# A change to a kernel

A Trainium2 kernel in raw Bass. Each change is traced through the code before it is run; then its result is given, and at the end why.

## The kernel

This version passes the check below. Parts that the changes do not touch are left out, as marked.

~~~python
from contextlib import ExitStack
import concourse.bass as bass
from concourse import mybir
P = 128
F32 = mybir.dt.float32
BF16 = mybir.dt.bfloat16
I32 = mybir.dt.int32
ALU = mybir.AluOpType
ACT = mybir.ActivationFunctionType
AX = mybir.AxisListType
LN_EPS = 1e-5
GT = 4
CREDIT = 2
LEAD = 4
RING = 6
MEAN, RSTD, SCALE, TOKEN, ROW = 128, 129, 130, 131, 132
def nth(g, last=None):
    if isinstance(g, int):
        g = max(g if last is None else min(g, last), -CREDIT)
    return g + 1 + CREDIT
def attention_moe(nc, x, ctx_in, g_xattn, g_ffn, Wq, bq, Wk, bk, Wv, bv, Wr, br, W1, W2, out):
    B, S, D = x.shape
    KD = ctx_in.shape[2]
    KA = KD + 1
    E, _, F = W1.shape
    N = B * S
    TILES = N // P
    NG = TILES // GT
    FC = F // P
    FFN_TILES = (N + E * (P - 1)) // P
    REGION = N + P
    SPARE = FFN_TILES - TILES
    STATS1 = [(0, 1), (1, 2)] + [(g, g + 2) for g in range(2, NG, 2)]
    LOOPS = FFN_TILES // RING
    TW = RING + 2
    TABLE = LOOPS * RING + TW
    FIRST_GROUPS, FIRST_LOOPS = NG - 3, 2
    FIRST_TILES = FIRST_LOOPS * RING
    LATER = TABLE - FIRST_TILES
    assert FIRST_GROUPS * GT * P - E * (P - 1) > (FIRST_TILES - 1) * P
    assert D == P and S == 64 and KD == 64 and GT * P == 512 and NG % 2 == 0 and NG > LEAD and F == 512
    assert (E - 1) * REGION // P < 256
    assert ROW == D + 4 and SPARE < E
    scratch = nc.dram_tensor("scratch", (E * REGION + SPARE * P, ROW), F32, kind="Internal").ap()
    x_tok = x.rearrange("b s d -> (b s) d").rearrange("(t p) d -> p t d", p=P)
    ctx_tok = ctx_in.rearrange("b s d -> (b s) d").rearrange("(t p) d -> p t d", p=P)
    out_tok = out.rearrange("b s d -> (b s) d")
    with ExitStack() as stack:
        def sb(name, shape, dt=F32):
            return stack.enter_context(nc.sbuf_tensor(name, shape, dt))
        def sem(name):
            return stack.enter_context(nc.semaphore(name))
# ... lines 53 to 66 left out
        before = sb("before", [P, P], BF16)
# ... lines 68 to 70 left out
        region_part = sb("region_part", [P, GT, E], BF16)
        region_of = sb("region_of", [1, E])
# ... lines 73 to 111 left out
        pad_rows = sb("pad_rows", [P, ROW])
        multiples = sb("multiples", [1, E, TILES + 1])
        tile_no = sb("tile_no", [1, LATER, E])
        tile_row = sb("tile_row", [1, LATER])
        ones_e = sb("ones_e", [1, E])
        expert = sb("expert", [1, LATER])
        weights_at = sb("weights_at", [1, TABLE], I32)
        tile_at = sb("tile_at", [1, TABLE], I32)
# ... lines 120 to 127 left out
        end_capped = sb("end_capped", [1, E + 1])
        taken = sb("taken", [1, E + 1])
        taken_step = sb("taken_step", [1, E])
        region_step = sb("region_step", [1, E])
        later_row = sb("later_row", [1, LATER])
        counts = sb("counts", [1, E])
        pad_at = sb("pad_at", [1, E], I32)
        full = sb("full", [1, E, TILES])
        n_tiles = sb("n_tiles", [1, E])
        left = sb("left", [1, E])
        end_tile = sb("end_tile", [1, E])
        passed = sb("passed", [1, LATER, E])
        row_step = sb("row_step", [1, E])
        moved = sb("moved", [1, LATER, E])
        moved_rows = sb("moved_rows", [1, LATER])
        tok = [sb(f"tok_{i}", [P, ROW]) for i in range(RING + FIRST_TILES)]
# ... lines 144 to 147 left out
        bank_xT = stack.enter_context(nc.psum_tensor("bank_xT", [P, 512], F32))
        bank_r = stack.enter_context(nc.psum_tensor("bank_r", [P, 512], F32))
        bank_q = stack.enter_context(nc.psum_tensor("bank_q", [P, 512], F32))
        bank_s = stack.enter_context(nc.psum_tensor("bank_s", [P, 512], F32))
        bank_p = stack.enter_context(nc.psum_tensor("bank_p", [P, 512], F32))
        bank_m = stack.enter_context(nc.psum_tensor("bank_m", [P, 512], F32))
        banks_o = stack.enter_context(nc.psum_tensor("banks_o", [P, 2, 512], F32))
        s_ps = bank_s[:, 0:GT * S].rearrange("p (t k) -> p t k", t=GT)
        lg_ps = bank_r[:, 0:GT * E].rearrange("p (t e) -> p t e", t=GT)
        pf_ps = bank_r[:, GT * E:2 * GT * E].rearrange("p (t e) -> p t e", t=GT)
        last_lg_ps = bank_s[:, 0:GT * E].rearrange("p (t e) -> p t e", t=GT)
        first_cnt_ps, cnt_ps = bank_q[:, 0:E], bank_s[:, 0:E]
        o_ps = banks_o[:, :, 0:2 * (D + 1)].rearrange("p b (t c) -> p b t c", c=D + 1)
        wT_ps, wkT_ps = bank_p[:, 0:D], bank_p[:, D:D + KA]
        wqk_ps, bqk_ps, wr_mean_ps = bank_m[:, 0:KA], bank_m[0:KA, KA:KA + 1], bank_r[:, 0:E]
        tT_ps = [bank_xT[:, 0:P], bank_m[:, 0:P]]
        h_ps = [bank_q, bank_p]
        y_ps = [banks_o[:, 0, 0:D], banks_o[:, 1, 0:D]]
# ... lines 166 to 175 left out
        def stages(*names):
            return [sem(n) for n in names]
# ... lines 178 to 187 left out
        first_scattered, scattered = sem("first_scattered"), sem("scattered")
        bn1, bn2, aggregated, max_done, sums_done, scaled_done, routing, recip_done, place_done = (
            sem("bn1"), sem("bn2"), sem("aggregated"), sem("max_done"), sem("sums_done"), sem("scaled_done"),
            sem("routing"), sem("recip_done"), sem("place_done"))
        ROUTING = 7
        eps1, pow1 = sem("eps1"), sem("pow1")
        wait_over, spare_written = sem("wait_over"), sem("spare_written")
        first_counts_done, first_table_ready = sem("first_counts_done"), sem("first_table_ready")
        counts_done, counts_copied, pad_at_ready, table_step, table_ready, pads_written = (
            sem("counts_done"), sem("counts_copied"), sem("pad_at_ready"), sem("table_step"),
            sem("table_ready"), sem("pads_written"))
        pads_ready = sem("pads_ready")
        tok_in = [sem(f"tok_in{i}") for i in range(RING + FIRST_TILES)]
        tok_out = [sem(f"tok_out{i}") for i in range(RING + FIRST_TILES)]
        ffn_dve = tokn_ready, toknT_copied, y_added = stages("tokn_ready", "toknT_copied", "y_added")
        ffn_pe = toknT_done, h_done, y_done = stages("toknT_done", "h_done", "y_done")
        gelu_done, w1_copied = sem("gelu_done"), sem("w1_copied")
        def steps(eng, body, tail):
            for k in range(LEAD):
                body(k, k // 2, k % 2)
            with eng.Fori(LEAD // 2, NG // 2) as i:
                for u in (0, 1):
                    body(i * 2 + u, i, u)
            body(NG, NG // 2, 0)
            tail()
        def x_of(g, t):
            return x_all[:, bass.ds(g * (GT * D) + t * D, D)]
        def live(k, lag):
            return not isinstance(k, int) or 0 <= k - lag < NG
        def tiles(eng, body, iteration=None):
            for j in range(FIRST_TILES):
                if iteration and j % RING == 0:
                    iteration(j // RING)
                body(j, j // RING, j % RING)
            with eng.Fori(FIRST_LOOPS, LOOPS) as i:
                if iteration:
                    iteration(i)
                for u in range(RING):
                    body(i * RING + u, i, u)
            if iteration:
                iteration(LOOPS)
            for j in range(LOOPS * RING, FFN_TILES):
                body(j, LOOPS, j % RING)
        def is_first(i):
            return isinstance(i, int) and i < FIRST_LOOPS
        def slot(i, u):
            return RING + i * RING + u if is_first(i) else u
        def uses(i):
            return 1 if is_first(i) else i - (FIRST_LOOPS - 1)
        def give_credit(eng, sems):
            for s in sems:
                eng.sem_inc(s, CREDIT)
        def wait_apart(eng, s, count):
            eng.wait_ge(s, count)
            eng.sem_inc(wait_over, 1)
        block = stack.enter_context(nc.Block())
        @block.sync
        def _(sp):
            def load_x(i):
                g0, g1 = STATS1[i]
                sp.dma_start(x_all[:, g0 * GT * D:g1 * GT * D].rearrange("p (t d) -> p t d", d=D),
                             x_tok[:, g0 * GT:g1 * GT, :]).then_inc(x_in[i], 16)
            def load_ctx(g, p):
                sp.dma_start(ctx_sb[p][:, :, 0:KD], ctx_tok[:, bass.ds(g * GT, GT), :]).then_inc(ctx_in_sem[p], 16)
            def load_expert(e):
                sp.dma_start(w1_sb[:, bass.ds(e * F, F)], W1.rearrange("e p f -> p e f")[:, bass.ds(e, 1), :]
                             .rearrange("p a f -> p (a f)")).then_inc(expert_w_in, 16)
                sp.dma_start(w2_sb[:, bass.ds(e * F, F)].rearrange("p (c d) -> p c d", d=D),
                             W2.rearrange("e (c p) d -> p (e c) d", p=P)[:, bass.ds(e * FC, FC), :]
                             ).then_inc(expert_w_in, 16)
# ... lines 258 to 278 left out
                for u in (0, 1):
                    g = i * 2 + u
                    sp.wait_ge(mix_done, nth(g - 2))
                    load_ctx(g, u)
                    load_expert(g + (E - NG))
            sp.wait_ge(pads_ready, 1)
            sp.dma_start(scratch[E * REGION:E * REGION + SPARE * P, :].rearrange("(t p) c -> p t c", p=P),
                         pad_rows[:].unsqueeze(1).broadcast_to([P, SPARE, ROW])).then_inc(spare_written, 16)
            at_regs = [sp.alloc_register(f"tile{m}") for m in range(RING)]
            def load_tiles(i, n, again):
                sp.reg_load(at_regs[0:n], tile_at[0:1, bass.ds(i * RING, n)])
                for u, r in enumerate(at_regs[0:n]):
                    at = sp.snap(r, min_val=0, max_val=E * REGION + (SPARE - 1) * P)
                    if again:
                        sp.wait_ge(tok_out[u], uses(i) * 16 - 16)
                    sp.dma_start(tok[slot(i, u)][:], scratch[bass.ds(at, P), :]).then_inc(tok_in[slot(i, u)], 16)
            sp.wait_ge(first_table_ready, 1)
            sp.wait_ge(first_scattered, 16 * GT * FIRST_GROUPS)
            for i in range(FIRST_LOOPS):
                load_tiles(i, RING, False)
            sp.wait_ge(pad_at_ready, 1)
            pad_regs = [sp.alloc_register(f"pad{e}") for e in range(E)]
            sp.reg_load(pad_regs, pad_at[0:1, :])
            for e, reg in enumerate(pad_regs):
                at = sp.snap(reg, min_val=e * REGION, max_val=e * REGION + N)
                sp.dma_start(scratch[bass.ds(at, P), :], pad_rows[:]).then_inc(pads_written, 16)
            sp.wait_ge(table_ready, 1)
            sp.wait_ge(scattered, 16 * GT * (NG - FIRST_GROUPS))
            sp.wait_ge(spare_written, 16)
            sp.wait_ge(pads_written, 16 * E)
            load_tiles(FIRST_LOOPS, RING, False)
            with sp.Fori(FIRST_LOOPS + 1, LOOPS) as i:
                load_tiles(i, RING, True)
            load_tiles(LOOPS, FFN_TILES - LOOPS * RING, True)
            for u in range(RING):
                sp.wait_ge(tok_out[u], 16 * (LOOPS - FIRST_LOOPS + (u < FFN_TILES - LOOPS * RING)))
            for j in range(FIRST_TILES):
                sp.wait_ge(tok_out[RING + j], 16)
        @block.gpsimd
        def _(pool):
# ... lines 319 to 328 left out
            def norm1(i):
                g0, g1 = STATS1[i]
                mean, var = (mv1[:, g0 * GT:g1 * GT, c:c + 1] for c in (0, 1))
                pool.wait_ge(ln1_stats, i + 1)
                nc.gpsimd.tensor_scalar(var, var, LN_EPS, None, ALU.add).then_inc(eps1, 1)
                nc.gpsimd.tensor_scalar(mean, mean, -1.0, None, ALU.mult)
                pool.wait_ge(eps1, i + 1)
                nc.gpsimd.tensor_tensor(var, var, minus_half[:, 0:(g1 - g0) * GT].unsqueeze(2), ALU.pow
                                        ).then_inc(pow1, 1)
                pool.wait_ge(pow1, i + 1)
                nc.gpsimd.tensor_tensor(mean, mean, var, ALU.mult).then_inc(norm1_ready, 1)
            nc.gpsimd.memset(probs[0][:], 0.0)
            nc.gpsimd.memset(probs[1][:], 0.0).then_inc(consts_ready, 1)
            pool.wait_ge(zeroed, 2)
            nc.gpsimd.affine_select(out=before[:], in_=before[:], compare_op=ALU.is_ge, fill=1.0, base=0,
                                    pattern=[[-1, P]], channel_multiplier=1)
            nc.gpsimd.memset(ones_b[:], 1.0)
            nc.gpsimd.memset(so_far[0][:], 0.0)
            nc.gpsimd.iota(region_part[:], [[0, GT], [REGION // P, E]], base=0, channel_multiplier=0,
                           allow_small_or_imprecise_dtypes=True)
            nc.gpsimd.iota(first_wins[:], [[0, GT], [-1, E]], base=E, channel_multiplier=0,
                           allow_small_or_imprecise_dtypes=True).then_inc(consts_ready, 1)
            norm1(0)
            norm1(1)
            nc.gpsimd.iota(rows[:, :, TOKEN:ROW].bitcast(I32), [[P, TILES]], base=0, channel_multiplier=1
                           ).then_inc(ids_ready, 1)
            nc.gpsimd.memset(pad_rows[:, 0:TOKEN], 0.0)
            nc.gpsimd.iota(pad_rows[:, TOKEN:ROW].bitcast(I32), [[0, 1]], base=N,
                           channel_multiplier=0).then_inc(pads_ready, 1)
            norm1(2)
            nc.gpsimd.iota(multiples[:], [[0, E], [P, TILES + 1]], base=0, channel_multiplier=0,
                           allow_small_or_imprecise_dtypes=True)
            norm1(3)
            nc.gpsimd.iota(tile_no[:], [[1, LATER], [0, E]], base=0, channel_multiplier=0,
                           allow_small_or_imprecise_dtypes=True)
            norm1(4)
            nc.gpsimd.iota(tile_row[:], [[P, LATER]], base=0, channel_multiplier=0,
                           allow_small_or_imprecise_dtypes=True)
            nc.gpsimd.iota(region_of[:], [[REGION, E]], base=0, channel_multiplier=0,
                           allow_small_or_imprecise_dtypes=True)
            nc.gpsimd.memset(first_end[:, 0:1], 0.0)
            nc.gpsimd.memset(taken[:, E:E + 1], 0.0)
            nc.gpsimd.memset(ones_e[:], 1.0).then_inc(table_consts, 1)
            def norm2(g):
                mean, var = mv2[g % 2][:, :, 0:1], mv2[g % 2][:, :, 1:2]
                rstd = rows[:, g * GT:(g + 1) * GT, RSTD:SCALE]
                pool.wait_ge(aggregated, g + 1)
                nc.gpsimd.tensor_copy(rows[:, g * GT:(g + 1) * GT, MEAN:RSTD], mean)
                pool.wait_ge(ln2_stats, nth(g))
                nc.gpsimd.tensor_tensor(rstd, var, minus_half[:, 0:GT].unsqueeze(2), ALU.pow).then_inc(rstd2_ready, 1)
            def scatter_rows(g, tiles):
                pool.wait_ge(placed, nth(g))
                for t in tiles:
                    nc.gpsimd.indirect_dma_start(
                        out=scratch, out_offset=bass.IndirectOffsetOnAxis(ap=row_at[:, g * GT + t:g * GT + t + 1], axis=0),
                        in_=rows[:, g * GT + t, :], in_offset=None
                        ).then_inc(first_scattered if g < FIRST_GROUPS else scattered, 16)
            pool.wait_ge(ids_ready, 1)
            norm2(0)
# ... lines 388 to 393 left out
            pool.wait_ge(rstd2_ready, nth(NG - 1))
            scatter_rows(NG - 2, range(GT))
            scatter_rows(NG - 1, range(GT))
            def scatter_tile(j, i, u):
                wait_apart(pool, y_added, nth(j))
                v = slot(i, u)
                nc.gpsimd.indirect_dma_start(
                    out=out_tok, out_offset=bass.IndirectOffsetOnAxis(ap=tok[v][:, TOKEN:ROW].bitcast(I32), axis=0),
                    in_=tok[v][:, 0:D], in_offset=None, bounds_check=N - 1, oob_is_err=False).then_inc(tok_out[v], 16)
            tiles(pool, scatter_tile)
        @block.scalar
        def _(act):
            give_credit(act, by_act)
            act.sem_inc(gelu_done, CREDIT)
# ... lines 408 to 411 left out
            def experts_of(i, n=TW):
                act.reg_load(w_regs[0:n], weights_at[0:1, bass.ds(i * RING, n)])
                w_at[:] = [act.snap(r, min_val=0, max_val=(E - 1) * F) for r in w_regs[0:n]]
            def copy_w1(u):
                nc.scalar.copy(w1_now[u % 2][:], w1_sb[:, bass.ds(w_at[u], F)]).then_inc(w1_copied, 1)
            def evacuate(dst, src, filled, freed, copied, g):
                act.wait_ge(filled, nth(g))
                act.wait_ge(freed, nth(g - 2))
                nc.scalar.copy(dst, src).then_inc(copied, 1)
            def normalise1(g, p):
                last_range = max(i for i, (g0, g1) in enumerate(STATS1) if not isinstance(g, int) or g0 <= g)
                act.wait_ge(norm1_ready, last_range + 1)
                act.wait_ge(xnT_done, nth(g - 2))
                mv_flat = mv1[:].rearrange("p t c -> p (t c)")
                for t in range(GT):
                    def stat(c):
                        return mv_flat[:, bass.ds(g * (GT * 2) + (t * 2 + c), 1)]
                    last = nc.scalar.activation(xn[p][:, t, :], x_of(g, t), ACT.Identity, bias=stat(0), scale=stat(1))
                last.then_inc(xn_ready, 1)
            def copy_qT(g, p):
                act.wait_ge(qT_done, nth(g))
                act.wait_ge(scores_done, nth(g - 2))
                nc.scalar.activation(qT[p][:], bank_q[0:KA, :], ACT.Identity, bias=bqk_sb[:, 0:1]
                                     ).then_inc(qT_copied, 1)
            def copy_probsT(g, p):
                evacuate(probsT[p][:], bank_p[:], probsT_done, mix_done, probsT_copied, g)
            def copy_mixT(g, p):
                evacuate(mixT[p][:], bank_m[0:KA, :], mix_done, attn_done, mixT_copied, g)
            def copy_x2T(g, p):
                evacuate(x2T[p][:], bank_p[:], x2T_done, logits_done, x2T_copied, g)
            def exp_scores(g, p):
                act.wait_ge(shifted_ready, nth(g))
                act.wait_ge(probsT_done, nth(g - 2))
                nc.scalar.activation(probs[p][0:S, :, 0:S], shifted[p][0:S], ACT.Exp)
                nc.scalar.activation(probs[p][S:P, :, S:P], shifted[p][S:P], ACT.Exp).then_inc(probs_ready, 1)
            def exp_logits(g, exp_neg):
                act.wait_ge(logits_ready, nth(g))
                nc.scalar.activation(exp_neg[:], logits[:], ACT.Exp, scale=-1.0).then_inc(exp_ready, 1)
# ... lines 450 to 486 left out
            def gelu(j, i, u):
                act.wait_ge(h_done, nth(j))
                act.wait_ge(y_done, nth(j - 2))
                nc.scalar.activation(hT[u % 2][:], h_ps[u % 2][:], ACT.Gelu).then_inc(gelu_done, 1)
                if isinstance(j, int) and j == FIRST_TILES - 3:
                    act.wait_ge(table_ready, 1)
                    experts_of(FIRST_LOOPS - 1)
                if not isinstance(j, int) or j + 2 < FFN_TILES:
                    copy_w1(u + 2)
            def look_up_experts(i):
                if not isinstance(i, int) or i > 0:
                    experts_of(i, RING if isinstance(i, int) and i == FIRST_LOOPS - 1 else TW)
            tiles(act, gelu, iteration=look_up_experts)
        @block.vector
        def _(dve):
            give_credit(dve, by_dve)
            give_credit(dve, ffn_dve)
            def fold_weights():
                dve.wait_ge(wT_ready, 1)
                nc.vector.tensor_copy(wqT_sb[:], wT_ps)
                nc.vector.tensor_copy(wkT_sb[:], wkT_ps).then_inc(wT_copied, 1)
                dve.wait_ge(folded, 1)
                nc.vector.tensor_copy(wqk_sb[:], wqk_ps).then_inc(folded_copied, 1)
                nc.vector.tensor_copy(bqk_sb[:], bqk_ps).then_inc(folded_copied, 1)
            def scale_weights():
                dve.wait_ge(value_w_in, 32)
                dve.wait_ge(gates_ready, 1)
                nc.vector.tensor_scalar(wvg_sb[:, 0:D], wv_sb[:], tanh_gates[0:KA, 0:1], None, ALU.mult)
                nc.vector.memset(wvg_sb[0:KD, D:D + 1], 0.0)
                nc.vector.memset(wvg_sb[KD:KA, D:D + 1], 1.0).then_inc(wv_ready, 1)
                dve.wait_ge(route_w_in, 32)
                dve.wait_ge(wr_mean_done, 1)
                nc.vector.tensor_tensor(wr_centred[:], wr_sb[:], wr_mean_ps, ALU.subtract).then_inc(wr_ready, 1)
            def layer_stats1(i):
                g0, g1 = STATS1[i]
                dve.wait_ge(x_in[i], 16)
                for t in range(g0 * GT, g1 * GT):
                    last = nc.vector.bn_stats(stats1[:, t, :], x_of(0, t))
                last.then_inc(bn1, 1)
                dve.wait_ge(bn1, i + 1)
                for t in range(g0 * GT, g1 * GT):
                    last = nc.vector.bn_aggr(mv1[:, t, :], stats1[:, t, :])
                last.then_inc(ln1_stats, 1)
            def softmax_shift(g, p):
                dve.wait_ge(scores_done, nth(g))
                nc.vector.tensor_reduce(rowmax[:], s_ps, AX.X, ALU.max).then_inc(max_done, 1)
                dve.wait_ge(max_done, g + 1)
                dve.wait_ge(probs_ready, nth(g - 2))
                nc.vector.tensor_tensor(shifted[p][:], s_ps, rowmax[:].unsqueeze(2).broadcast_to([P, GT, S]),
                                        ALU.subtract).then_inc(shifted_ready, 1)
            def layer_stats2(g, p):
                dve.wait_ge(x2_ready, nth(g))
                for t in range(GT):
                    last = nc.vector.bn_stats(stats2[:, t, :], x2[p][:, t, :])
                last.then_inc(bn2, 1)
            def aggregate_stats2(g, p):
                wait_apart(dve, bn2, g + 1)
                wait_apart(dve, rstd2_ready, nth(g - 2))
                for t in range(GT):
                    last = nc.vector.bn_aggr(mv2[p][:, t, :], stats2[:, t, :])
                last.then_inc(aggregated, 1)
                dve.wait_ge(aggregated, g + 1)
                nc.vector.tensor_scalar(mv2[p][:, :, 1:2], mv2[p][:, :, 1:2], LN_EPS, None, ALU.add
                                        ).then_inc(ln2_stats, 1)
                nc.vector.tensor_copy(rows[:, bass.ds(g * GT, GT), 0:D], x2[p][:])
            def column(g, c):
                return rows[:, bass.ds(g * GT, GT), c:c + 1]
            def route_logits(g, lg_ps=lg_ps):
                wide = [P, GT, E]
                dve.wait_ge(logits_done, nth(g))
                dve.wait_ge(rstd2_ready, nth(g))
                nc.vector.tensor_tensor(scaled[:], lg_ps, column(g, RSTD).broadcast_to(wide), ALU.mult
                                        ).then_inc(scaled_done, 1)
                dve.wait_ge(scaled_done, g + 1)
                dve.wait_ge(exp_ready, nth(g - 1))
                nc.vector.tensor_tensor(logits[:], scaled[:], br_sb[:].unsqueeze(1).broadcast_to(wide), ALU.add
                                        ).then_inc(logits_ready, 1)
            def residual_and_choose(k, u, adds, chooses, copies=(), exp_neg=exp_neg):
                r, g, p = k - 2, k - 3, 1 - u
                wide = [P, GT, E]
                def residual(t):
                    if adds:
                        last = nc.vector.scalar_tensor_tensor(
                            out=x2[u][:, t, :], in0=o_ps[:, t // 2, t % 2, 0:D],
                            scalar=inv_sum[:, t // 2, t % 2, :], in1=x_of(r, t), op0=ALU.mult, op1=ALU.add)
                        if t == GT - 1:
                            last.then_inc(x2_ready, 1)
                    elif t >= GT - len(copies):
                        j = copies[t - GT]
                        copy_transposed(j, j % 2)
                if chooses:
                    dve.wait_ge(exp_ready, nth(g))
                    nc.vector.tensor_scalar(one_plus[:], exp_neg[:], 1.0, None, ALU.add).then_inc(routing, 1)
                    dve.wait_ge(routing, g * ROUTING + 1)
                    nc.vector.tensor_reduce(least[:], one_plus[:], AX.X, ALU.min).then_inc(routing, 1)
                if adds:
                    dve.wait_ge(attn_done, nth(r))
# ... lines 584 to 592 left out
                if chooses:
                    dve.wait_ge(routing, g * ROUTING + 3)
                    nc.vector.tensor_tensor(rank_max[:], is_max[:], first_wins[:], ALU.mult).then_inc(routing, 1)
                residual(1)
                if chooses:
                    dve.wait_ge(routing, g * ROUTING + 4)
                    nc.vector.tensor_reduce(best[:], rank_max[:], AX.X, ALU.max).then_inc(routing, 1)
                residual(2)
                if chooses:
# ... lines 602 to 616 left out
            def place_rows(g, p):
                dve.wait_ge(prefix_done, nth(g))
                nc.vector.tensor_tensor(place_of[:], pf_ps, onehot[p][:], ALU.mult).then_inc(place_done, 1)
                dve.wait_ge(place_done, g + 1)
                with nc.allow_low_precision(reason="whole numbers below 2**24 are exact"):
                    nc.vector.tensor_reduce(row_at[:, bass.ds(g * GT, GT)], place_of[:], AX.X, ALU.add
                                            ).then_inc(placed, 1)
            def body(k, i, u):
                v = 1 - u
# ... lines 626 to 638 left out
            def tail():
# ... lines 640 to 656 left out
                place_rows(NG - 2, 0)
                residual_and_choose(NG + 2, 0, False, True, exp_neg=exp_neg_last)
                copy_transposed(3, 1)
                normalise_tile(4, 0, 4)
                count_taken_tiles()
                dve.wait_ge(counts_done, 1)
                nc.vector.tensor_copy(counts[:], cnt_ps[0:1, :]).then_inc(counts_copied, 1)
                dve.wait_ge(counts_copied, 1)
                nc.vector.tensor_tensor(pad_at[:], counts[:], region_of[:], ALU.add).then_inc(pad_at_ready, 1)
                place_rows(NG - 1, 1)
            table = [0]
            def link(ins):
                table[0] += 1
                ins.then_inc(table_step, 1)
                dve.wait_ge(table_step, table[0])
            def find_first_tiles():
                deep = [1, FIRST_TILES, E]
                dve.wait_ge(table_consts, 1)
                dve.wait_ge(first_counts_done, 1)
                link(nc.vector.tensor_copy(first_counts[:], first_cnt_ps[0:1, :]))
                link(nc.vector.tensor_tensor(first_full[:], first_counts[:].unsqueeze(2).broadcast_to([1, E, FIRST_TILES]),
                                             multiples[:, :, 1:FIRST_TILES + 1], ALU.is_ge))
                link(nc.vector.tensor_reduce(first_n[:], first_full[:], AX.X, ALU.add))
                link(nc.vector.tensor_tensor_scan(first_end[:, 1:E + 1], ones_e[:], first_n[:], 0.0,
                                                  ALU.mult, ALU.add))
                link(nc.vector.tensor_tensor(first_passed[:], first_end[:, 1:E + 1].unsqueeze(1).broadcast_to(deep),
                                             tile_no[:, 0:FIRST_TILES, :], ALU.is_le))
# ... lines 684 to 695 left out
            def count_taken_tiles():
                link(nc.vector.tensor_scalar(end_capped[:], first_end[:], float(FIRST_TILES), None, ALU.min))
                link(nc.vector.tensor_tensor(taken[:, 0:E], end_capped[:, 1:E + 1], end_capped[:, 0:E],
                                             ALU.subtract))
                nc.vector.scalar_tensor_tensor(out=later_row[:], in0=taken[:, 0:1].broadcast_to([1, LATER]),
                                               scalar=float(P), in1=tile_row[:], op0=ALU.mult, op1=ALU.add)
                link(nc.vector.tensor_tensor(taken_step[:], taken[:, 1:E + 1], taken[:, 0:E], ALU.subtract))
                link(nc.vector.tensor_scalar(region_step[:], taken_step[:], float(P), float(REGION),
                                             ALU.mult, ALU.add))
            def find_later_tiles():
                link(nc.vector.tensor_tensor(full[:], counts[:].unsqueeze(2).broadcast_to([1, E, TILES]),
                                             multiples[:, :, 0:TILES], ALU.is_gt))
                link(nc.vector.tensor_reduce(n_tiles[:], full[:], AX.X, ALU.add))
            def sum_tiles():
                link(nc.vector.tensor_tensor(left[:], n_tiles[:], taken[:, 0:E], ALU.subtract))
                nc.vector.scalar_tensor_tensor(out=row_step[:], in0=left[:], scalar=float(-P), in1=region_step[:],
                                               op0=ALU.mult, op1=ALU.add)
                link(nc.vector.tensor_tensor_scan(end_tile[:], ones_e[:], left[:], 0.0, ALU.mult, ALU.add))
            def pass_experts():
                deep = [1, LATER, E]
                link(nc.vector.tensor_tensor(passed[:], end_tile[:].unsqueeze(1).broadcast_to(deep), tile_no[:],
                                             ALU.is_le))
                link(nc.vector.tensor_tensor(moved[:], passed[:], row_step[:].unsqueeze(1).broadcast_to(deep),
                                             ALU.mult))
            def place_later_tiles():
                nc.vector.tensor_reduce(moved_rows[:], moved[:], AX.X, ALU.add)
                link(nc.vector.tensor_reduce(expert[:], passed[:], AX.X, ALU.add))
                nc.vector.tensor_tensor(tile_at[:, FIRST_TILES:TABLE], moved_rows[:], later_row[:], ALU.add)
                nc.vector.tensor_scalar(weights_at[:, FIRST_TILES:TABLE], expert[:], float(E - 1), float(F), ALU.min,
                                        ALU.mult).then_inc(table_ready, 1)
            LATER_TABLE = (find_later_tiles, sum_tiles, pass_experts, place_later_tiles)
            def normalise_tile(j, i, u):
                v = slot(i, u)
                dve.wait_ge(tok_in[v], uses(i) * 16)
                dve.wait_ge(toknT_done, nth(j - 2))
                nc.vector.tensor_scalar(tokn[u % 2][:], tok[v][:, 0:D], tok[v][:, MEAN:RSTD], tok[v][:, RSTD:SCALE],
                                        ALU.subtract, ALU.mult).then_inc(tokn_ready, 1)
            def copy_transposed(j, u):
                dve.wait_ge(toknT_done, nth(j))
                dve.wait_ge(h_done, nth(j - 2))
                nc.vector.tensor_copy(toknT[u % 2][:], tT_ps[u % 2]).then_inc(toknT_copied, 1)
            def residual2(j, i, u):
                tile = tok[slot(i, u)]
                dve.wait_ge(y_done, nth(j))
                nc.vector.scalar_tensor_tensor(out=tile[:, 0:D], in0=y_ps[u % 2], scalar=tile[:, SCALE:TOKEN],
                                               in1=tile[:, 0:D], op0=ALU.mult, op1=ALU.add).then_inc(y_added, 1)
            def tile(j, i, u):
                if not isinstance(j, int) or 2 <= j and j + 2 < FFN_TILES:
                    copy_transposed(j + 2, u + 2)
                    if not isinstance(j, int) or j + 3 < FFN_TILES:
                        normalise_tile(j + 3, i + (u + 3) // RING, (u + 3) % RING)
                if isinstance(j, int) and 2 <= j < 2 + len(LATER_TABLE):
                    LATER_TABLE[j - 2]()
                residual2(j, i, u)
            layer_stats1(0)
            fold_weights()
            layer_stats1(1)
            scale_weights()
            layer_stats1(2)
            dve.wait_ge(consts_ready, 3)
            steps(dve, body, tail)
            tiles(dve, tile)
        @block.tensor
        def _(pe):
            give_credit(pe, by_pe)
            give_credit(pe, ffn_pe)
            def keep_busy(n):
                for _ in range(n):
                    nc.tensor.matmul(bank_s[:], ident[:], probs[0][:], start=True, stop=True)
# ... lines 765 to 768 left out
            nc.tensor.transpose(wT_ps, wq_sb[:], ident[:])
            nc.tensor.transpose(wkT_ps, wk_sb[:], ident[0:KA, 0:KA]).then_inc(wT_ready, 1)
            pe.wait_ge(wT_copied, 1)
            nc.tensor.matmul(wqk_ps, wqT_sb[:], wkT_sb[:], start=True, stop=True)
            nc.tensor.matmul(bqk_ps, wkT_sb[:], bq_col[:], start=True, stop=True).then_inc(folded, 1)
            keep_busy(1)
            pe.wait_ge(route_w_in, 32)
            pe.wait_ge(zeroed, 2)
            nc.tensor.matmul(wr_mean_ps, averaging[:], wr_sb[:], start=True, stop=True).then_inc(wr_mean_done, 1)
            def transposes(dst, src, done):
                for t in range(GT):
                    last = nc.tensor.transpose(dst[:, t * P:(t + 1) * P], src[t], ident[:])
                last.then_inc(done, 1)
            def scores(g, p):
                pe.wait_ge(qT_copied, nth(g))
                pe.wait_ge(ctxT_copied, nth(g))
                pe.wait_ge(shifted_ready, nth(g - 1))
                for t in range(GT):
                    for b in range(2):
                        cols = slice(t * P + b * S, t * P + b * S + S)
                        last = nc.tensor.matmul(s_ps[b * S:b * S + S, t, :], qT[p][:, cols], ctxT[p][:, cols],
                                                start=True, stop=True)
                last.then_inc(scores_done, 1)
            def prefix(g, p):
                pe.wait_ge(onehot_ready, nth(g))
                pe.wait_ge(placed, nth(g - 1))
                pe.wait_ge(consts_ready, 3)
                nc.tensor.matmul(pf_ps, before[:], onehot[p][:], start=True, stop=False)
                for t in range(GT - 1):
                    nc.tensor.matmul(pf_ps[:, t + 1:GT, :], ones_b[:],
                                     onehot[p][:, t:t + 1, :].broadcast_to([P, GT - 1 - t, E]),
                                     start=False, stop=False)
                nc.tensor.matmul(pf_ps, ones_b[:], region_part[:], start=False, stop=False)
                nc.tensor.matmul(pf_ps, ones_b[:], so_far[p][:].unsqueeze(1).broadcast_to([P, GT, E]),
                                 start=False, stop=True).then_inc(prefix_done, 1)
            def transpose_probs(g, p):
                pe.wait_ge(probs_ready, nth(g))
                pe.wait_ge(x2T_copied, nth(g - 2))
                transposes(bank_p, [probs[p][:, t, :] for t in range(GT)], probsT_done)
            def transpose_x2(g, p):
                pe.wait_ge(x2_ready, nth(g))
                pe.wait_ge(probsT_copied, nth(g + 1, NG - 1))
                pe.wait_ge(x2T_copied, nth(g - 1))
                transposes(bank_p, [x2[p][:, t, :] for t in range(GT)], x2T_done)
            def mix(g, p):
                pe.wait_ge(probsT_copied, nth(g))
                pe.wait_ge(mixT_copied, nth(g - 1))
                for t in range(GT):
                    last = nc.tensor.matmul(bank_m[0:KA, t * P:(t + 1) * P], ctx_sb[p][:, t, :],
                                            probsT[p][:, t * P:(t + 1) * P], start=True, stop=True)
                last.then_inc(mix_done, 1)
            def attend(g, p):
                pe.wait_ge(mixT_copied, nth(g))
                pe.wait_ge(x2_ready, nth(g - 1))
                for t in range(GT):
                    last = nc.tensor.matmul(o_ps[:, t // 2, t % 2, :], mixT[p][:, t * P:(t + 1) * P], wvg_sb[:],
                                            start=True, stop=True)
                last.then_inc(attn_done, 1)
            def route(g, p, lg_ps):
                pe.wait_ge(x2T_copied, nth(g))
                for t in range(GT):
                    last = nc.tensor.matmul(lg_ps[:, t, :], x2T[p][:, t * P:(t + 1) * P], wr_centred[:],
                                            start=(t == 0), stop=(t == GT - 1))
                last.then_inc(logits_done, 1)
            def body(k, i, u):
# ... lines 834 to 840 left out
                if live(k, 1):
                    pe.wait_ge(xnT_copied, nth(k - 1))
                    pe.wait_ge(qT_copied, nth(k - 2))
                    nc.tensor.matmul(bank_q[0:KA, :], wqk_sb[:], xnT[v][:], start=True, stop=True).then_inc(qT_done, 1)
                    pe.wait_ge(ctx_in_sem[v], (i + u) * 16)
                    transposes(bank_xT[0:KA, :], [ctx_sb[v][:, t, :] for t in range(GT)], ctxT_done)
# ... lines 847 to 856 left out
                if live(k, 3):
                    pe.wait_ge(placed, nth(k - 4))
                    route(k - 3, v, lg_ps)
                if isinstance(k, int) and k == 2:
# ... lines 861 to 863 left out
            def transpose_tile(j, u):
                pe.wait_ge(tokn_ready, nth(j))
                pe.wait_ge(toknT_copied, nth(j - 2))
                nc.tensor.transpose(tT_ps[u % 2], tokn[u % 2][:], ident[:]).then_inc(toknT_done, 1)
            def up(j, u):
                pe.wait_ge(toknT_copied, nth(j))
                pe.wait_ge(w1_copied, j + 1)
                pe.wait_ge(gelu_done, nth(j - 2))
                for c in range(FC):
                    last = nc.tensor.matmul(h_ps[u % 2][:, c * P:(c + 1) * P], w1_now[u % 2][:, c * P:(c + 1) * P],
                                            toknT[u % 2][:], start=True, stop=True)
                last.then_inc(h_done, 1)
            def tail():
# ... lines 877 to 884 left out
                attend(NG - 1, 1)
                pe.wait_ge(placed, nth(NG - 3))
                route(NG - 2, 0, lg_ps)
                transpose_x2(NG - 1, 1)
# ... lines 889 to 896 left out
            def end_routing():
                pe.wait_ge(onehot_ready, nth(NG - 1))
                pe.wait_ge(logits_ready, nth(NG - 1))
                nc.tensor.matmul(cnt_ps, ones_b[:], so_far[NG % 2][:], start=True, stop=True).then_inc(counts_done, 1)
                prefix(NG - 1, 1)
            steps(pe, body, tail)
            w_regs = [pe.alloc_register(f"w{m}") for m in range(RING)]
            w_at = []
            def experts_of(i):
                pe.reg_load(w_regs, weights_at[0:1, bass.ds(i * RING, RING)])
                w_at[:] = [pe.snap(r, min_val=0, max_val=(E - 1) * F) for r in w_regs]
            def down(j, u, at):
                pe.wait_ge(gelu_done, nth(j))
                pe.wait_ge(y_added, nth(j - 2))
                for c in range(FC):
                    last = nc.tensor.matmul(y_ps[u % 2], hT[u % 2][:, c * P:(c + 1) * P],
                                            w2_sb[:, bass.ds(at + c * D, D)], start=(c == 0), stop=(c == FC - 1))
                last.then_inc(y_done, 1)
            pe.wait_ge(expert_w_in, 16 * 2 * E)
            pe.wait_ge(first_table_ready, 1)
            def tile(j, i, u):
                if not isinstance(j, int) or 1 <= j and j + 2 < FFN_TILES:
                    transpose_tile(j + 2, u)
                if not isinstance(j, int) or 1 <= j and j + 1 < FFN_TILES:
                    up(j + 1, u + 1)
                if isinstance(j, int) and j == 1:
                    end_routing()
                down(j, u, w_at[u])
                if isinstance(j, int) and j == FIRST_TILES - 1:
                    pe.wait_ge(table_ready, 1)
            tiles(pe, tile, iteration=experts_of)
_INS = ["x", "ctx_512", "g_xattn", "g_ffn", "L0_xattn_Wq", "L0_xattn_bq", "L0_xattn_Wk", "L0_xattn_bk",
        "L0_xattn_Wv", "L0_xattn_bv", "L0_ffn_Wr", "L0_ffn_br", "L0_ffn_W1", "L0_ffn_W2"]
def kernel(**inputs):
    import numpy as _np
    import concourse.bacc as _bacc
    from concourse import mybir as _mybir
# ... lines 934 to 936 left out
    for name in _INS:
        a = _np.ascontiguousarray(inputs[name])
        arrays[f"in_{name}_dram"] = a
        args.append(nc.dram_tensor(f"in_{name}_dram", a.shape, _mybir.dt.from_np(a.dtype), kind="ExternalInput").ap())
    shape = _np.shape(inputs["x"])
    args.append(nc.dram_tensor("out_0_dram", shape, _mybir.dt.float32, kind="ExternalOutput").ap())
# ... lines 943 to 946 left out
~~~

## The check

Each version is built for the chip and then run in the instruction-level simulator with its race detector on. The run must end, and the outputs must be finite and agree with the reference within bounds. A version can fail by a data race, a semaphore race, a deadlock, NaN or inf, wrong values, a read of memory that it has not written, or a refusal by the build. The simulator fills memory that was never written with NaN and refuses most reads of bytes that still belong to an earlier tile.

## Change 1, to the kernel above

~~~diff
--- before.py
+++ after.py
@@ -29,7 +29,6 @@
     FC = F // P
     FFN_TILES = (N + E * (P - 1)) // P
     REGION = N + P
-    SPARE = FFN_TILES - TILES
     STATS1 = [(0, 1), (1, 2)] + [(g, g + 2) for g in range(2, NG, 2)]
     LOOPS = FFN_TILES // RING
     TW = RING + 2
@@ -39,9 +38,9 @@
     LATER = TABLE - FIRST_TILES
     assert FIRST_GROUPS * GT * P - E * (P - 1) > (FIRST_TILES - 1) * P
     assert D == P and S == 64 and KD == 64 and GT * P == 512 and NG % 2 == 0 and NG > LEAD and F == 512
-    assert (E - 1) * REGION // P < 256
-    assert ROW == D + 4 and SPARE < E
-    scratch = nc.dram_tensor("scratch", (E * REGION + SPARE * P, ROW), F32, kind="Internal").ap()
+    assert (E - 1) * REGION // P + 1 < 256
+    assert ROW == D + 4
+    scratch = nc.dram_tensor("scratch", (E * REGION, ROW), F32, kind="Internal").ap()
     x_tok = x.rearrange("b s d -> (b s) d").rearrange("(t p) d -> p t d", p=P)
     ctx_tok = ctx_in.rearrange("b s d -> (b s) d").rearrange("(t p) d -> p t d", p=P)
     out_tok = out.rearrange("b s d -> (b s) d")
@@ -131,7 +130,17 @@
         region_step = sb("region_step", [1, E])
         later_row = sb("later_row", [1, LATER])
         counts = sb("counts", [1, E])
-        pad_at = sb("pad_at", [1, E], I32)
+        last_at = sb("last_at", [1, E + 1])
+        last_step = sb("last_step", [1, E])
+        last_moved = sb("last_moved", [1, LATER, E])
+        last_row = sb("last_row", [1, LATER])
+        unshifted = sb("unshifted", [1, LATER])
+        starts = sb("starts", [1, LATER])
+        repeats = sb("repeats", [1, LATER])
+        ones_row = sb("ones_row", [1, P])
+        row_no = sb("row_no", [P, 1])
+        skip = sb("skip", [P, LATER])
+        token_at = sb("token_at", [P, LATER], I32)
         full = sb("full", [1, E, TILES])
         n_tiles = sb("n_tiles", [1, E])
         left = sb("left", [1, E])
@@ -156,7 +165,7 @@
         lg_ps = bank_r[:, 0:GT * E].rearrange("p (t e) -> p t e", t=GT)
         pf_ps = bank_r[:, GT * E:2 * GT * E].rearrange("p (t e) -> p t e", t=GT)
         last_lg_ps = bank_s[:, 0:GT * E].rearrange("p (t e) -> p t e", t=GT)
-        first_cnt_ps, cnt_ps = bank_q[:, 0:E], bank_s[:, 0:E]
+        first_cnt_ps, cnt_ps, repeats_ps = bank_q[:, 0:E], bank_s[:, 0:E], bank_r[:, 0:LATER]
         o_ps = banks_o[:, :, 0:2 * (D + 1)].rearrange("p b (t c) -> p b t c", c=D + 1)
         wT_ps, wkT_ps = bank_p[:, 0:D], bank_p[:, D:D + KA]
         wqk_ps, bqk_ps, wr_mean_ps = bank_m[:, 0:KA], bank_m[0:KA, KA:KA + 1], bank_r[:, 0:E]
@@ -191,11 +200,10 @@
             sem("routing"), sem("recip_done"), sem("place_done"))
         ROUTING = 7
         eps1, pow1 = sem("eps1"), sem("pow1")
-        wait_over, spare_written = sem("wait_over"), sem("spare_written")
+        wait_over, guards_written = sem("wait_over"), sem("guards_written")
         first_counts_done, first_table_ready = sem("first_counts_done"), sem("first_table_ready")
-        counts_done, counts_copied, pad_at_ready, table_step, table_ready, pads_written = (
-            sem("counts_done"), sem("counts_copied"), sem("pad_at_ready"), sem("table_step"),
-            sem("table_ready"), sem("pads_written"))
+        counts_done, table_step, table_ready = sem("counts_done"), sem("table_step"), sem("table_ready")
+        repeats_done, skip_ready = sem("repeats_done"), sem("skip_ready")
         pads_ready = sem("pads_ready")
         tok_in = [sem(f"tok_in{i}") for i in range(RING + FIRST_TILES)]
         tok_out = [sem(f"tok_out{i}") for i in range(RING + FIRST_TILES)]
@@ -282,13 +290,13 @@
                     load_ctx(g, u)
                     load_expert(g + (E - NG))
             sp.wait_ge(pads_ready, 1)
-            sp.dma_start(scratch[E * REGION:E * REGION + SPARE * P, :].rearrange("(t p) c -> p t c", p=P),
-                         pad_rows[:].unsqueeze(1).broadcast_to([P, SPARE, ROW])).then_inc(spare_written, 16)
+            sp.dma_start(scratch.rearrange("(e r) c -> r e c", r=REGION)[0:P, :, :],
+                         pad_rows[:].unsqueeze(1).broadcast_to([P, E, ROW])).then_inc(guards_written, 16)
             at_regs = [sp.alloc_register(f"tile{m}") for m in range(RING)]
             def load_tiles(i, n, again):
                 sp.reg_load(at_regs[0:n], tile_at[0:1, bass.ds(i * RING, n)])
                 for u, r in enumerate(at_regs[0:n]):
-                    at = sp.snap(r, min_val=0, max_val=E * REGION + (SPARE - 1) * P)
+                    at = sp.snap(r, min_val=0, max_val=E * REGION - P)
                     if again:
                         sp.wait_ge(tok_out[u], uses(i) * 16 - 16)
                     sp.dma_start(tok[slot(i, u)][:], scratch[bass.ds(at, P), :]).then_inc(tok_in[slot(i, u)], 16)
@@ -296,16 +304,9 @@
             sp.wait_ge(first_scattered, 16 * GT * FIRST_GROUPS)
             for i in range(FIRST_LOOPS):
                 load_tiles(i, RING, False)
-            sp.wait_ge(pad_at_ready, 1)
-            pad_regs = [sp.alloc_register(f"pad{e}") for e in range(E)]
-            sp.reg_load(pad_regs, pad_at[0:1, :])
-            for e, reg in enumerate(pad_regs):
-                at = sp.snap(reg, min_val=e * REGION, max_val=e * REGION + N)
-                sp.dma_start(scratch[bass.ds(at, P), :], pad_rows[:]).then_inc(pads_written, 16)
             sp.wait_ge(table_ready, 1)
             sp.wait_ge(scattered, 16 * GT * (NG - FIRST_GROUPS))
-            sp.wait_ge(spare_written, 16)
-            sp.wait_ge(pads_written, 16 * E)
+            sp.wait_ge(guards_written, 16)
             load_tiles(FIRST_LOOPS, RING, False)
             with sp.Fori(FIRST_LOOPS + 1, LOOPS) as i:
                 load_tiles(i, RING, True)
@@ -344,7 +345,7 @@
                                     pattern=[[-1, P]], channel_multiplier=1)
             nc.gpsimd.memset(ones_b[:], 1.0)
             nc.gpsimd.memset(so_far[0][:], 0.0)
-            nc.gpsimd.iota(region_part[:], [[0, GT], [REGION // P, E]], base=0, channel_multiplier=0,
+            nc.gpsimd.iota(region_part[:], [[0, GT], [REGION // P, E]], base=1, channel_multiplier=0,
                            allow_small_or_imprecise_dtypes=True)
             nc.gpsimd.iota(first_wins[:], [[0, GT], [-1, E]], base=E, channel_multiplier=0,
                            allow_small_or_imprecise_dtypes=True).then_inc(consts_ready, 1)
@@ -362,12 +363,15 @@
             nc.gpsimd.iota(tile_no[:], [[1, LATER], [0, E]], base=0, channel_multiplier=0,
                            allow_small_or_imprecise_dtypes=True)
             norm1(4)
-            nc.gpsimd.iota(tile_row[:], [[P, LATER]], base=0, channel_multiplier=0,
+            nc.gpsimd.iota(tile_row[:], [[P, LATER]], base=P, channel_multiplier=0,
                            allow_small_or_imprecise_dtypes=True)
             nc.gpsimd.iota(region_of[:], [[REGION, E]], base=0, channel_multiplier=0,
                            allow_small_or_imprecise_dtypes=True)
             nc.gpsimd.memset(first_end[:, 0:1], 0.0)
             nc.gpsimd.memset(taken[:, E:E + 1], 0.0)
+            nc.gpsimd.memset(last_at[:, E:E + 1], 0.0)
+            nc.gpsimd.memset(ones_row[:], 1.0)
+            nc.gpsimd.iota(row_no[:], [[0, 1]], base=0, channel_multiplier=1, allow_small_or_imprecise_dtypes=True)
             nc.gpsimd.memset(ones_e[:], 1.0).then_inc(table_consts, 1)
             def norm2(g):
                 mean, var = mv2[g % 2][:, :, 0:1], mv2[g % 2][:, :, 1:2]
@@ -397,8 +401,9 @@
             def scatter_tile(j, i, u):
                 wait_apart(pool, y_added, nth(j))
                 v = slot(i, u)
+                at = tok[v][:, TOKEN:ROW].bitcast(I32) if is_first(i) else token_at[:, u:u + 1]
                 nc.gpsimd.indirect_dma_start(
-                    out=out_tok, out_offset=bass.IndirectOffsetOnAxis(ap=tok[v][:, TOKEN:ROW].bitcast(I32), axis=0),
+                    out=out_tok, out_offset=bass.IndirectOffsetOnAxis(ap=at, axis=0),
                     in_=tok[v][:, 0:D], in_offset=None, bounds_check=N - 1, oob_is_err=False).then_inc(tok_out[v], 16)
             tiles(pool, scatter_tile)
         @block.scalar
@@ -660,9 +665,9 @@
                 normalise_tile(4, 0, 4)
                 count_taken_tiles()
                 dve.wait_ge(counts_done, 1)
-                nc.vector.tensor_copy(counts[:], cnt_ps[0:1, :]).then_inc(counts_copied, 1)
-                dve.wait_ge(counts_copied, 1)
-                nc.vector.tensor_tensor(pad_at[:], counts[:], region_of[:], ALU.add).then_inc(pad_at_ready, 1)
+                link(nc.vector.tensor_copy(counts[:], cnt_ps[0:1, :]))
+                link(nc.vector.tensor_tensor(last_at[:, 0:E], counts[:], region_of[:], ALU.add))
+                nc.vector.tensor_tensor(last_step[:], last_at[:, 1:E + 1], last_at[:, 0:E], ALU.subtract)
                 place_rows(NG - 1, 1)
             table = [0]
             def link(ins):
@@ -715,12 +720,18 @@
                 deep = [1, LATER, E]
                 link(nc.vector.tensor_tensor(passed[:], end_tile[:].unsqueeze(1).broadcast_to(deep), tile_no[:],
                                              ALU.is_le))
+                nc.vector.tensor_tensor(last_moved[:], passed[:], last_step[:].unsqueeze(1).broadcast_to(deep), ALU.mult)
                 link(nc.vector.tensor_tensor(moved[:], passed[:], row_step[:].unsqueeze(1).broadcast_to(deep),
                                              ALU.mult))
             def place_later_tiles():
-                nc.vector.tensor_reduce(moved_rows[:], moved[:], AX.X, ALU.add)
-                link(nc.vector.tensor_reduce(expert[:], passed[:], AX.X, ALU.add))
-                nc.vector.tensor_tensor(tile_at[:, FIRST_TILES:TABLE], moved_rows[:], later_row[:], ALU.add)
+                nc.vector.tensor_reduce(last_row[:], last_moved[:], AX.X, ALU.add)
+                link(nc.vector.tensor_reduce(moved_rows[:], moved[:], AX.X, ALU.add))
+                nc.vector.tensor_reduce(expert[:], passed[:], AX.X, ALU.add)
+                link(nc.vector.tensor_tensor(unshifted[:], moved_rows[:], later_row[:], ALU.add))
+                link(nc.vector.scalar_tensor_tensor(out=starts[:], in0=last_row[:], scalar=last_at[:, 0:1],
+                                                    in1=unshifted[:], op0=ALU.add, op1=ALU.min))
+                nc.vector.tensor_copy(tile_at[:, FIRST_TILES:TABLE], starts[:])
+                nc.vector.tensor_tensor(repeats[:], unshifted[:], starts[:], ALU.subtract)
                 nc.vector.tensor_scalar(weights_at[:, FIRST_TILES:TABLE], expert[:], float(E - 1), float(F), ALU.min,
                                         ALU.mult).then_inc(table_ready, 1)
             LATER_TABLE = (find_later_tiles, sum_tiles, pass_experts, place_later_tiles)
@@ -734,8 +745,20 @@
                 dve.wait_ge(toknT_done, nth(j))
                 dve.wait_ge(h_done, nth(j - 2))
                 nc.vector.tensor_copy(toknT[u % 2][:], tT_ps[u % 2]).then_inc(toknT_copied, 1)
+            def find_repeats():
+                dve.wait_ge(repeats_done, 1)
+                nc.vector.tensor_scalar(skip[:], repeats_ps, row_no[:], float(N), ALU.is_gt, ALU.mult
+                                        ).then_inc(skip_ready, 1)
+                dve.wait_ge(skip_ready, 1)
             def residual2(j, i, u):
                 tile = tok[slot(i, u)]
+                if not is_first(i):
+                    if isinstance(j, int) and j == FIRST_TILES:
+                        find_repeats()
+                    v = slot(i, u)
+                    dve.wait_ge(tok_in[v], uses(i) * 16)
+                    nc.vector.tensor_tensor(token_at[:, u:u + 1], tile[:, TOKEN:ROW].bitcast(I32),
+                                            skip[:, bass.ds(j - FIRST_TILES, 1)], ALU.max)
                 dve.wait_ge(y_done, nth(j))
                 nc.vector.scalar_tensor_tensor(out=tile[:, 0:D], in0=y_ps[u % 2], scalar=tile[:, SCALE:TOKEN],
                                                in1=tile[:, 0:D], op0=ALU.mult, op1=ALU.add).then_inc(y_added, 1)
@@ -924,6 +947,9 @@
                 down(j, u, w_at[u])
                 if isinstance(j, int) and j == FIRST_TILES - 1:
                     pe.wait_ge(table_ready, 1)
+                    pe.wait_ge(placed, nth(NG - 1))
+                    nc.tensor.matmul(repeats_ps, ones_row[:], repeats[:], start=True, stop=True
+                                     ).then_inc(repeats_done, 1)
             tiles(pe, tile, iteration=experts_of)
 _INS = ["x", "ctx_512", "g_xattn", "g_ffn", "L0_xattn_Wq", "L0_xattn_bq", "L0_xattn_Wk", "L0_xattn_bk",
         "L0_xattn_Wv", "L0_xattn_bv", "L0_ffn_Wr", "L0_ffn_br", "L0_ffn_W1", "L0_ffn_W2"]
~~~

### Trace

1. The hunks in order.
- SPARE goes; `scratch` shrinks to `(E * REGION, ROW)`; one assert becomes `(E - 1) * REGION // P + 1 < 256`.
- `pad_at` goes; SBUF names arrive: `last_at`, `last_step`, `last_moved`, `last_row`, `unshifted`, `starts`, `repeats`, `ones_row`, `row_no`, `skip`, `token_at`.
- `repeats_ps = bank_r[:, 0:LATER]` aliases the columns of `lg_ps`.
- Semaphores: `guards_written`, `repeats_done` and `skip_ready` in; `spare_written`, `counts_copied`, `pad_at_ready`, `pads_written` out.
- SP writes E guard blocks in one DMA; the pad DMAs and their waits go; the snap bound changes.
- Pool: `region_part` base 1, `tile_row` base P, new constants before `table_consts`; the later scatters take indices from `token_at`.
- DVE: `last_at` and `last_step` in tail, new table arithmetic, `find_repeats`, a `token_at` write in `residual2`.
- PE: one matmul into `repeats_ps` after tile `FIRST_TILES - 1`.

2. Sizes. Pool issues norm1(0) to norm1(4), which fits five STATS1 entries and NG = 8, so TILES = 32 and N = 4096. E is not printed; with E = 8, FFN_TILES = (4096 + 1016)//128 = 39, LOOPS = 6, TABLE = 6*6 + 8 = 44, FIRST_TILES = 12, LATER = 32. REGION = 4224 and 7*33 + 1 = 232 < 256, so `region_part` stays exact in bf16. The new tensors add at most a few KiB per partition; `last_moved` is 32*8*4 = 1024 bytes.

3. Do the addresses agree? The column sum of `region_part` over `ones_b` gives 128*(33e + 1) = e*REGION + P, so tokens start behind a guard of P rows. The largest row is e*REGION + P + 4095, the last one of the region. `tile_row` with base P gives `later_row` the same shift. The first table's placing lines are left out, so whether it takes the shift from `tile_row` cannot be checked here.

4. Do the last tiles overlap correctly? `last_at[e]` = counts + e*REGION is the start of the final 128 rows. With count 50 at e = 1: unshifted 4352, last_at 4274, starts 4274, repeats 78. Rows 0 to 77 are guard rows, the other 50 are tokens. Past every expert, `last_at[E]` = 0 makes last_row + last_at[0] = 0, so starts = 0 and repeats is huge: all rows are meant to be skipped. The snap bound E*REGION - P equals the largest `last_at`. The arithmetic holds.

5. Are the DVE chains ordered? `counts` and `last_at[:, 0:E]` are linked. `last_step` is followed by linked operations before pass_experts reads it. `last_moved` precedes linked `moved`; `last_row` precedes linked `moved_rows`; `expert` precedes linked `unshifted`; `starts` is linked before its readers. The Trainium skill (PSUM page) states VectorE's queue as strict FIFO, and each link waits on a completion behind these writes. `last_at[:, E]` is zeroed before the Pool instruction that increments `table_consts`, which DVE waits on in find_first_tiles.

6. Are the removed SP waits replaced? The later loads wait `guards_written` at 16, the full count of one DMA. The guard DMA starts after `pads_ready`. Its destination keeps rows r in dim 0, e in dim 1 on the DRAM side, against the source `[P, E, ROW]`; shapes match. Token scatters start at row P of each region, so guards and tokens are disjoint.

7. Is the PE matmul safe? lhsT `ones_row` is [1, 128] and rhs `repeats` [1, 32], output [128, 32] fp32, one bank. PE waits `table_ready`, which follows the DVE write of `repeats` and, through DVE, `table_consts`. `start=True` clears the bank's bits, but the prefix group ended at j = 1. `pe.wait_ge(placed, nth(NG - 1))` asks for 10 = 8 + 2 credits, reached when place_rows(7) has read `pf_ps`. DVE issues table_ready at j = 5, needing nothing of PE's j = 11. No cycle.

8. Who reads the product? `find_repeats` waits `repeats_done`, then writes `skip[:]` from PSUM with scalar `row_no[:]` and immediate N. Operands are legal: one PSUM tensor, one [P,1] pointer. No other line writes `skip`: Pool's new constants are last_at, ones_row and row_no only.

9. When is `find_repeats` called? Its only call is under `if isinstance(j, int) and j == FIRST_TILES:` inside residual2. Run `tiles(dve, tile)`:
- static trips `for j in range(FIRST_TILES)`: j = 0 to 11, where `is_first(i)` is true and the block is not entered;
- `with eng.Fori(FIRST_LOOPS, LOOPS) as i`: i from 2 to 5, j = `i * RING + u`, a loop value and no Python int. Runtime tile 12 is i = 2, u = 0 here. The code treats such j as non-int elsewhere, as in `if not isinstance(j, int) or ...`;
- static trips `range(LOOPS * RING, FFN_TILES)`: j = 36, 37, 38, i = 6; none is 12.
So the condition is never true while the instructions are made, and the write of `skip` is never emitted. For 12 to be a trailing trip, LOOPS would have to be 2. The SP code has `Fori(FIRST_LOOPS + 1, LOOPS)`, and FFN_TILES is at least TILES = 32, so LOOPS is at least 5.

10. Follow the first loop trip. At i = 2, u = 0 `is_first(i)` is false, so DVE waits `tok_in[0]` at uses = 1, 16, then runs tensor_tensor max of `tile[:, TOKEN:ROW].bitcast(I32)` with `skip[:, bass.ds(j - FIRST_TILES, 1)]`. That is column 0 of `skip`, bytes nobody has written. The read lies on every schedule and needs no race. Its product becomes a scatter index for Pool.

11. Remaining place: reuse of `token_at[:, u]`. DVE's write waits `tok_in[u]` of the new load, which SP issued after `tok_out[u]` of the previous scatter, so the earlier index read is over. Pool reads it after `y_added`, later in DVE's order. Closed.

12. Forecast. The layout, the overlap arithmetic and the waits check out. The certain fault is the guard on a Python int at a tile living in the dynamic loop: `skip` is read at tile 12 without any write. Later effects, such as NaN turned into an index or wrong rows scattered, come after that read, so a read of never-written memory should be met first.

Verdict before the run: it reads memory that it has not written, or goes out of bounds (chance of passing: 3 in 100).

### Result

The version read memory that it had not written, or went out of bounds.

~~~text
RuntimeError: Attempt to read data for sbuf tensor skip (id: 110) accessed memory that's uninitialized
~~~

## Trying a fix

Step 9 found this fault: `j == FIRST_TILES` never holds for a Python int, so `find_repeats` is not emitted and the message's `skip` (id 110) stays unwritten. The call belongs after the residual of static trip `FIRST_TILES - 1`, where PE issues the matmul behind `repeats_done`.

~~~diff
--- before.py
+++ after.py
@@ -754,6 +754,4 @@
                 tile = tok[slot(i, u)]
                 if not is_first(i):
-                    if isinstance(j, int) and j == FIRST_TILES:
-                        find_repeats()
                     v = slot(i, u)
                     dve.wait_ge(tok_in[v], uses(i) * 16)
@@ -763,4 +761,6 @@
                 nc.vector.scalar_tensor_tensor(out=tile[:, 0:D], in0=y_ps[u % 2], scalar=tile[:, SCALE:TOKEN],
                                                in1=tile[:, 0:D], op0=ALU.mult, op1=ALU.add).then_inc(y_added, 1)
+                if isinstance(j, int) and j == FIRST_TILES - 1:
+                    find_repeats()
             def tile(j, i, u):
                 if not isinstance(j, int) or 2 <= j and j + 2 < FFN_TILES:
~~~

All LATER columns of `skip` are now written once, before the dynamic loop reads any. The new wait could deadlock, but PE's matmul follows `down(FIRST_TILES - 1)`, whose `y_done` DVE has already passed, and needs only `table_ready` and `placed`, both earlier in DVE's order. The first fault could still hide a wrong row offset in the left-out first-table lines or a race on `token_at`; the printed arithmetic and waits speak against both. Chance of passing: 82 in 100.

The patched version passed the check.

The run confirms that the one write of `skip`, emitted in static trip `FIRST_TILES - 1`, comes before the loop's reads and that its wait on `repeats_done` does not deadlock; the patched version was not run on a chip. The patch cures the fault and gives up no part of the change. DVE now waits for the product before it goes on to the loop, a wait that the first read needs in any case. The printed arithmetic could not rule out a wrong offset in the left-out first-table lines; only the passing run speaks for them.

## Why change 1 failed

The deciding rule comes from the code's own tracing of j: an `isinstance(j, int)` guard emits instructions only in the unrolled trips of `tiles`, so a write under such a guard that the dynamic loop reads has to be emitted in a static trip before it. Before the change these lines needed no such write, because every scatter of `scatter_tile` took its index from `tok[v][:, TOKEN:ROW]`. A chip would take leftover SBUF values into the scatter index. A large one makes `bounds_check=N - 1` drop a row and a smaller one can redirect it, so wrong output is likely (not run).

The trace in hindsight. The forecast was right, and by the real cause. Step 9 decided it by splitting `tiles` into static and loop trips and finding j = 12 in neither static range; step 10 followed that to the unwritten column. Steps 9 and 10 hold. Recounted: nth(7) = 10, LOOPS = 6 and LATER = 32 at E = 8, repeats 78 for a count of 50. Step 2 took E = 8 as a guess and NG from the `norm1` calls; step 3 left the first table's lines open. The patched version passes with the table arithmetic, the `repeats_ps` matmul and the dropped pad waits unchanged, which eases those doubts for the simulator only.

To carry over. When a change hangs a one-time setup write on `isinstance(j, int) and j == constant`, list which trips are unrolled and which lie in the dynamic loop, and check that the constant falls in an unrolled trip whose write comes before the first read.
